# A change to a kernel

A Trainium2 kernel in raw Bass. Each change is traced through the code before it is run; then its result is given, and at the end why.

## The inputs

From the reference program:

~~~python
kernel_name = 'mk_gnn_resnorm_d1_gnn_r8_4b4870'
~~~

The reference program's inputs, by name, type and shape:

~~~text
x: float32 [6250, 128]
src: int32 [200000]
dst: int32 [200000]
edge_type_32: int32 [200000]
node_type_16: int32 [6250]
L0_gnn_Wk: float32 [2, 16, 128, 128]
L0_gnn_Wq: float32 [2, 16, 128, 128]
L0_gnn_Wv: float32 [2, 16, 128, 128]
L0_gnn_Wa: float32 [2, 16, 128, 128]
L0_gnn_Watt: float32 [2, 8, 32, 16, 16]
L0_gnn_Wmsg: float32 [2, 8, 32, 16, 16]
L0_gnn_pri: float32 [2, 8, 32]
L0_gnn_skip: float32 [2, 16]
L0_gnn_ln_g: float32 [2, 128]
L0_gnn_ln_b: float32 [2, 128]
L0_gnn_ff_w: float32 [128, 128]
L0_gnn_ff_b: float32 [128]
~~~

## The kernel

This version passes the check below. Parts that the changes do not touch are left out, as marked.

~~~python
from contextlib import ExitStack
import numpy as np
import concourse.bass as bass
from concourse import mybir
F32 = mybir.dt.float32
BF16 = mybir.dt.bfloat16
I32 = mybir.dt.int32
ALU = mybir.AluOpType
ACT = mybir.ActivationFunctionType
AX = mybir.AxisListType.X
ds = bass.ds
P = 128
N, E, D = 6250, 200000, 128
H, HS, NT, RT, L = 8, 16, 16, 32, 2
# ... lines 15 to 17 left out
CT = 16
QT = CT // 4
# ... lines 20 to 27 left out
REC = D + H
ITEMS = NK + NT - 1
QDUMP = NPAD + P
TP = 8
# ... lines 32 to 34 left out
ONE = 1
# ... lines 36 to 38 left out
assert ET % GT == 0 and FULL == P - 1 and CT * H == P
def program(nc, x, src, dst, etype, ntype, Wk, Wq, Wv, Wa, Watt, Wmsg, pri, skip, ln_g, ln_b, ff_w, ff_b, out):
# ... lines 41 to 58 left out
    part_d = dram("part_d", (EP, REC))
    max_d = dram("max_d", (ET * H, 2))
# ... lines 61 to 71 left out
    before = sb(whole, "before", [P, P])
# ... lines 73 to 125 left out
    with nc.Block() as block:
# ... lines 127 to 129 left out
        def _(pool):
# ... lines 131 to 134 left out
            pool.iota(iota_hp[:], [[1, CT], [0, H]], base=0, channel_multiplier=0,
# ... lines 136 to 221 left out
    turn_ps = ps(st, "turn_ps", [P, 2, 512])
    by_tile = lambda a: a.rearrange("(g t) -> t g", t=GT)
    with nc.Block() as block:
# ... lines 225 to 259 left out
        def _(dve):
            dve.wait_ge(s_load, 64)
            dve.wait_ge(s_i, 1)
            dve.tensor_tensor(local_g[:], rank_g[:], rank_g[:, :, 0:1].broadcast_to([GT, NG, P]), ALU.subtract).then_inc(s_dve, 1)
# ... lines 264 to 276 left out
            dve.tensor_tensor(hot_high[:], lane[0:GT, 0:NK].unsqueeze(1).broadcast_to([GT, NG, NK]),
                              high[:].unsqueeze(2).broadcast_to([GT, NG, NK]), ALU.is_equal)
            dve.tensor_tensor(hot_low[:], lane[0:GT, :].unsqueeze(1).broadcast_to([GT, NG, P]),
                              low[:].unsqueeze(2).broadcast_to([GT, NG, P]), ALU.is_equal).then_inc(s_dve, 1)
            dve.wait_ge(s_span, 48)
            dve.tensor_tensor(move_c[:], span_c[:, 0, 0:1].broadcast_to([NCH, CT]), span_c[:, 0, :], ALU.subtract)
# ... lines 283 to 289 left out
            dve.tensor_tensor(window_bf[:], rank_g[:], base_g[:].unsqueeze(2).broadcast_to([GT, NG, P]), ALU.subtract).then_inc(s_win, 1)
        @block.scalar
        def _(act):
            for g in range(NG):
                act.wait_ge(s_pe, g + 1)
                act.copy(local_c[:, g * GT:(g + 1) * GT], turn_ps[:, g % 2, 0:GT])
                act.copy(row_c[:, g * GT:(g + 1) * GT], turn_ps[:, g % 2, GT:2 * GT]).then_inc(s_act, 1)
        @block.tensor
        def _(pe):
            pe.wait_ge(s_load, 64)
            pe.wait_ge(s_dve, 1)
            for g in range(NG):
                if g >= 2:
                    pe.wait_ge(s_act, g - 1)
                for i, tile in enumerate((local_g, row_g)):
                    last = pe.transpose(turn_ps[:, g % 2, i * GT:(i + 1) * GT], tile[:, g, :], ident[0:GT, 0:GT])
# ... lines 306 to 336 left out
    with nc.Block() as block:
# ... lines 338 to 362 left out
        def _(sp):
# ... lines 364 to 366 left out
            sp.dma_start(types[:, 0:N], ntype.rearrange("(a n) -> a n", a=1).broadcast_to([NT, N])).then_inc(s_load, 16)
# ... lines 368 to 370 left out
        def _(dve):
# ... lines 372 to 407 left out
            dve.tensor_tensor(edges[:, :, 0, :], edges[:, :, 0, :], info[:, :, 0:1].broadcast_to([P, NK, P]), ALU.is_equal)
# ... lines 409 to 448 left out
    def project(tag, source, weight, result, cols, typed=True, sync=None, gpsimd=None):
# ... lines 450 to 458 left out
        with nc.Block() as block:
# ... lines 460 to 473 left out
            def copy_round(act, i):
                act.wait_ge(s_turn, i * U + U)
                act.wait_ge(s_prod, ONE + i * U)
                act.copy(turned[:], stage_ps[:, 0:U, :]).then_inc(s_turned, 1)
            @block.scalar
            def _(act):
                act.sem_inc(s_prod, ONE)
# ... lines 481 to 507 left out
            def _(dve):
                dve.memset(mask[:], 0.0).then_inc(s_free, 3)
                with dve.Fori(0, rounds) as i:
                    for b in range(U):
                        n = i * U + b
                        if not typed:
                            dve.wait_ge(s_prod, ONE + n + 1)
# ... lines 515 to 521 left out
                        dve.wait_ge(s_prod, ONE + n + 1)
# ... lines 523 to 534 left out
    def norm_rows(dve, s, count, s_square, s_root, rows, square, mean, var, finish):
        def wide(a, ks):
            return a[:, ks].unsqueeze(2).broadcast_to([P, ks.stop - ks.start, D])
# ... lines 538 to 560 left out
    with nc.Fori(0, L) as l:
# ... lines 562 to 586 left out
        def load_edge_w(sp):
            for h in range(H):
                sp.dma_start(pri_c[h * HS:(h + 1) * HS, :], pri[ds(l, 1), h, :].broadcast_to([HS, RT])).then_inc(s_ew, 16)
            for i, w in enumerate((Watt, Wmsg)):
                for h in range(H):
                    rows = slice(h * HS, (h + 1) * HS)
                    cols = slice(h * HS % HALF, h * HS % HALF + HS)
                    sp.dma_start(edge_w[rows, i, :, cols], w[ds(l, 1), h, :, :, :].rearrange("a t i o -> i (a t) o")
                                 ).then_inc(s_ew, 16)
            sp.wait_ge(s_ew, 16 * 3 * H)
# ... lines 597 to 616 left out
        with nc.Block() as block:
# ... lines 618 to 628 left out
            def _(pool):
                for s in (s_kc, s_vc):
                    pool.sem_inc(s, ONE)
                with pool.Fori(0, NK // TU) as i:
                    for j in range(TU):
                        pool.wait_ge(s_row, i * TU + j + 1)
                        for q in range(NPC):
                            n = (i * TU + j) * NPC + q
                            pool.wait_ge(s_kc, ONE + (n + 1) * 2)
                            pool.wait_ge(s_vc, ONE + (n + 1) * 2)
# ... lines 639 to 659 left out
            def _(pe):
                pe.wait_ge(s_stage, 1)
                turn(pe, 0)
                with pe.Fori(0, NK // TU) as i:
                    for j in range(TU):
                        n = i * TU + j
                        pe.wait_ge(s_turned, n + 1)
                        for g in range(RT // TG):
# ... lines 668 to 670 left out
                            ts = slice(g // 2 * TP, (g // 2 + 1) * TP)
                            pe.wait_ge(s_scaled, g // 2 + 1)
                            for a, (bank, s, s_copied) in enumerate(((k_ps, s_k, s_kc), (v_ps, s_v, s_vc))):
                                rows = half_of(a, g)
                                if g >= 2:
                                    pe.wait_ge(s_copied, ONE + n * (RT // TG) + g - 1)
                                else:
                                    pe.wait_ge(s_copied, ONE + n * (RT // TG))
                                pe.matmul(bank[:, g % 2, :], kv_t[rows, slot[j], a, :],
                                          edge_w[rows, a, ts, :].rearrange("p t o -> p (t o)"),
# ... lines 681 to 689 left out
            def _(dve):
                dve.wait_ge(s_turn, 1)
                dve.tensor_copy(kv_t[:, 0], kvt_ps[:, 0]).then_inc(s_turned, 1)
                for q in range(NPC):
                    ts = slice(q * TP, (q + 1) * TP)
                    dve.scalar_tensor_tensor(edge_w[:, 0, ts], edge_w[:, 0, ts], HS ** -0.5,
                                             pri_c[:, ts].unsqueeze(2).broadcast_to([P, TP, HALF]), ALU.mult, ALU.mult).then_inc(s_scaled, 1)
# ... lines 697 to 733 left out
        pv = sb(st, "pv", [P, 2, CT, REC])
        sums = sb(st, "sums", [P, 2, CT, REC])
# ... lines 736 to 738 left out
        turn_ps = ps(st, "turn_ps", [P, 4, P])
        sum_ps = ps(st, "sum_ps", [P, 3, 512])
        with nc.Block() as block:
            two = lambda n: [sem(f"e_{n}{b}") for b in range(2)]
            (s_idx, s_q, s_loc, s_flag, s_of, s_to, s_qe, s_kq, s_score, s_turn, s_turned, s_scan, s_below, s_exp,
             s_prob, s_pcol, s_used, s_ends, s_endsd, s_out, s_go) = (two(n) for n in (
                 "idx", "q", "loc", "flag", "of", "to", "qe", "kq", "score", "turn", "turned", "scan", "below",
                 "exp", "prob", "pcol", "used", "ends", "endsd", "out", "go"))
# ... lines 747 to 757 left out
            def _(pool):
                for s in (*s_turn, *s_used, *s_endsd, *s_out, *s_sumc, *(s for quarters in s_pv for s in quarters)):
                    pool.sem_inc(s, ONE)
                with pool.Fori(0, NCH // 2) as i:
                    for b in range(2):
                        pool.wait_ge(s_idx[b], i + 1)
                        pool.sem_inc(s_go[0], 1)
                        for t in range(CT):
                            if t % QT == 0:
                                pool.wait_ge(s_pv[b][t // QT], ONE + i)
                                pool.sem_inc(s_go[0], 1)
                            pool.indirect_dma_start(out=kv_e[:, b, t, :], out_offset=None, in_=table_d,
                                                    in_offset=bass.IndirectOffsetOnAxis(ap=row_s[:, b, t:t + 1], axis=0)
                                                    ).then_inc(s_kv[b][t // QT], 16)
            def kvs(eng, b, q, i):
                eng.wait_ge(s_kv[b][q], l * (NCH // 2 * 16 * QT) + (i + 1) * 16 * QT)
            def load_ranks(sp, c, b, i, first=False):
                if not first:
                    sp.wait_ge(s_qe[b], i * 4)
                sp.dma_start(local_b[:, b, :], loc_d[ds(c, 1), 0, :].broadcast_to([P, CT * P])).then_inc(s_loc[b], 16)
                slow = sp.value_load(slow_r[0:1, ds(c, 1)], min_val=0, max_val=1)
                with sp.If(slow == 0):
                    r = sp.value_load(first_r[0:1, ds(c * CT, 1)], min_val=0, max_val=NPAD)
                    sp.dma_start(q_w[:, b, 0, :], q_d[ds(r, P), :]).then_inc(s_q[b], 16)
                with sp.Else():
                    for t in range(CT):
                        r = sp.value_load(first_r[0:1, ds(c * CT + t, 1)], min_val=0, max_val=NPAD)
                        sp.dma_start(q_w[:, b, t, :], q_d[ds(r, P), :]).then_inc(s_win, 16)
                    sp.wait_ge(s_win, 16 * CT)
                    sp.sem_clear(s_win)
                    sp.sem_inc(s_q[b], 16)
            @block.sync
            def _(sp):
                for b in range(2):
                    load_ranks(sp, b, b, 0, first=True)
                with sp.Fori(0, NCH // 2) as i:
                    for b in range(2):
                        c = i * 2 + b
                        sp.wait_ge(s_turn[b], ONE + i)
                        sp.sem_inc(s_go[1], 1)
                        for d, rows in ((0, fwd_d), (1, rev_d)):
                            sp.dma_start(flag[:, b, d, :], rows[ds(c, 1), :, :].rearrange("a t e -> t (a e)")).then_inc(s_flag[b], 16)
                        load_ranks(sp, c + 2, b, i + 1)
                for b in range(2):
                    sp.wait_ge(s_q[b], (NCH // 2 + 1) * 16)
            def spread_ranks(dve, c, b, i):
                dve.wait_ge(s_loc[b], (i + 1) * 16)
                for q in range(4):
                    dve.tensor_scalar(of_rank[:, b, q * QT:(q + 1) * QT, :].rearrange("p t e -> p (t e)"),
                                      local_b[:, b, q * QT * P:(q + 1) * QT * P], part[:], None, ALU.is_equal).then_inc(s_of[b], 1)
            def place_edges(dve, c, b, i, q):
                dve.wait_ge(s_used[b], ONE + i)
                dve.tensor_tensor(to_rank[:, b, q * QT:(q + 1) * QT], lane[:].unsqueeze(1).broadcast_to([P, QT, P]),
                                  local_c[:, ds(c * CT + q * QT, QT)].unsqueeze(2).broadcast_to([P, QT, P]), ALU.is_equal
                                  ).then_inc(s_to[b], 1)
            @block.vector
            def _(dve):
                for b in range(2):
                    spread_ranks(dve, b, b, 0)
                for q in range(4):
                    place_edges(dve, 0, 0, 0, q)
                with dve.Fori(0, NCH // 2) as i:
                    for b in range(2):
                        c = i * 2 + b
                        for q in range(4):
                            ts = slice(q * QT, (q + 1) * QT)
                            dve.wait_ge(s_qe[b], i * 4 + q + 1)
                            kvs(dve, b, q, i)
                            dve.tensor_tensor(kq[:, ts], kv_e[:, b, ts, 0:D], qe_ps[:, q * QT * D:(q + 1) * QT * D].rearrange(
                                "p (t f) -> p t f", t=QT), ALU.mult).then_inc(s_kq[b], 1)
                            dve.wait_ge(s_kq[b], i * 4 + q + 1)
                            dve.tensor_reduce(score[:, q * QT * H:(q + 1) * QT * H], kq[:, ts].rearrange("p t (h d) -> p (t h) d", h=H),
                                              AX, ALU.add).then_inc(s_score[b], 1)
                            if q in (1, 2):
                                place_edges(dve, c + 1, 1 - b, i + b, 2 * q - 2)
                                place_edges(dve, c + 1, 1 - b, i + b, 2 * q - 1)
                        dve.wait_ge(s_turned[b], i + 1)
                        dve.tensor_tensor_scan(run_max[:], turn_ps[:, 1, :], score_t[:], -BIG, ALU.add, ALU.max).then_inc(s_scan[b], 1)
                        dve.wait_ge(s_scan[b], i * 2 + 1)
                        dve.tensor_tensor_scan(rank_max[:, ::-1], turn_ps[:, 2, ::-1], run_max[:, ::-1], -BIG, ALU.add, ALU.max
                                               ).then_inc(s_scan[b], 1)
# ... lines 839 to 850 stand in the diff
                for b in range(2):
                    act.copy(row_s[:, b, :], row_c[:, b * CT:(b + 1) * CT]).then_inc(s_idx[b], 1)
                with act.Fori(0, NCH // 2) as i:
                    for b in range(2):
                        c = i * 2 + b
                        for q in range(4):
                            kvs(act, b, q, i)
                        act.copy(row_s[:, b, :], row_c[:, ds((c + 2) * CT, CT)]).then_inc(s_idx[b], 1)
                        act.wait_ge(s_turn[b], ONE + i + 1)
                        act.copy(score_t[:], turn_ps[:, 0, :]).then_inc(s_turned[b], 1)
                        act.wait_ge(s_below[b], i + 1)
                        act.activation(prob_t[:], below[:], ACT.Exp).then_inc(s_exp[b], 1)
                        act.wait_ge(s_endsd[b], ONE + i * 16)
                        act.copy(ends_max[:, b, :], rank_max[:, 0:P:P - 1]).then_inc(s_ends[b], 1)
                        act.wait_ge(s_ends[b], i + 1)
                        act.dma_start(ends_d[ds(c, 1), :, :].rearrange("a p k -> p (a k)"), ends_max[:, b, :]).then_inc(s_endsd[b], 16)
                        act.wait_ge(s_prob[b], i + 1)
                        act.wait_ge(s_used[b], ONE + i)
                        act.copy(pv[:, b, :, D:REC], turn_ps[:, 3, :].rearrange("p (t h) -> p t h", t=CT)).then_inc(s_pcol[b], 1)
                        act.wait_ge(s_out[b], ONE + i * 16)
                        for n, (t0, t1) in enumerate(batches):
                            if n == len(batches) - 1:
                                act.wait_ge(s_used[b], ONE + i + 1)
                            elif n % 3 == 2:
                                act.wait_ge(s_sum[2], c + 1)
                            else:
                                act.wait_ge(s_sum[n % 3], c * 2 + n // 3 + 1)
                            last = act.copy(sums[:, b, t0:t1, :], sum_ps[:, n % 3, 0:(t1 - t0) * REC].rearrange("p (t f) -> p t f", f=REC)
                                            ).then_inc(s_sumc[n % 3], 1)
                        for k in range(3):
                            act.wait_ge(s_sumc[k], ONE + c * 2 + 2)
                        act.dma_start(out_d[ds(c, 1), :, :, :].rearrange("a j t f -> j (a t) f"), sums[:, b]).then_inc(s_out[b], 16)
                for b in range(2):
                    act.wait_ge(s_out[b], ONE + NCH // 2 * 16)
                    act.wait_ge(s_endsd[b], ONE + NCH // 2 * 16)
            def spread_q(pe, slow, b, q, i):
                for t in range(q * QT, (q + 1) * QT):
                    rows = q_w[:, b, 0, :] if t == 0 else q_w[:, b, ds(slow * t, 1), :].rearrange("p a f -> p (a f)")
                    last = pe.matmul(qe_ps[:, t * D:(t + 1) * D], of_rank[:, b, t, :], rows, start=True, stop=True)
                last.then_inc(s_qe[b], 1)
            @block.tensor
            def _(pe):
                slow = pe.value_load(slow_r[0:1, 0:1], min_val=0, max_val=1)
                pe.wait_ge(s_q[0], 16)
                pe.wait_ge(s_of[0], 4)
                for q in range(4):
                    spread_q(pe, slow, 0, q, 0)
                with pe.Fori(0, NCH // 2) as i:
                    for b in range(2):
                        c = i * 2 + b
                        slow = pe.value_load(slow_r[0:1, ds(c + 1, 1)], min_val=0, max_val=1)
                        pe.wait_ge(s_q[1 - b], (i + b + 1) * 16)
                        pe.wait_ge(s_of[1 - b], (i + b + 1) * 4)
                        for q in range(3):
                            pe.wait_ge(s_kq[b], i * 4 + q + 1)
                            spread_q(pe, slow, 1 - b, q, i + b)
                        pe.wait_ge(s_score[b], (i + 1) * 4)
                        pe.transpose(turn_ps[:, 0, :], score[:], ident[:])
                        pe.wait_ge(s_flag[b], (i + 1) * 32)
                        for d in range(2):
                            last = pe.matmul(turn_ps[:, 1 + d, :], spread[:], flag[:, b, d, :], start=True, stop=True)
                        last.then_inc(s_turn[b], 1)
                        spread_q(pe, slow, 1 - b, 3, i + b)
                        pe.wait_ge(s_exp[b], i + 1)
                        pe.transpose(turn_ps[:, 3, :], prob_t[:], ident[:]).then_inc(s_prob[b], 1)
                        pe.wait_ge(s_to[b], (i + 1) * 4)
                        pe.wait_ge(s_pcol[b], i + 1)
                        for n, (t0, t1) in enumerate(batches):
                            pe.wait_ge(s_pv[b][(t1 - 1) // QT], ONE + i + 1)
                            pe.wait_ge(s_sumc[n % 3], ONE + c * 2 + n // 3)
                            for t in range(t0, t1):
                                last = pe.matmul(sum_ps[:, n % 3, (t - t0) * REC:(t - t0 + 1) * REC], to_rank[:, b, t, :],
                                                 pv[:, b, t, :], start=True, stop=True)
                            last.then_inc(s_sum[n % 3] if n < len(batches) - 1 else s_used[b], 1)
        st.close()
        st = ExitStack()
        part_f = sb(st, "part_f", [GT, NG, REC])
        part_l = sb(st, "part_l", [GT, NG, REC])
        part_m = sb(st, "part_m", [GT, NG, 2 * H])
        wide = sb(st, "wide", [GT, NG, 4, D])
        cont_b = sb(st, "cont_b", [P, ET])
        through = sb(st, "through", [P, ET])
# ... lines 933 to 940 left out
        with nc.Block() as block:
# ... lines 942 to 950 left out
            def _(sp):
                sp.dma_start(part_f[:], first_rows).then_inc(s_load, 16)
                sp.dma_start(part_m[:], max_d.rearrange("(g t h) k -> t g (h k)", t=GT, h=H)).then_inc(s_load, 16)
                for tile, array in ((cont_b, cont_d), (through, single_d)):
                    sp.dma_start(tile[:], array.rearrange("(a n) -> a n", a=1).broadcast_to([P, ET])).then_inc(s_load, 16)
# ... lines 956 to 985 left out
            def _(dve):
# ... lines 987 to 989 left out
                for g in range(NG):
                    for j, a in enumerate((part_f[:, g, D:REC], part_l[:, g, D:REC], pm[:, g, :, 0], pm[:, g, :, 1])):
                        last = dve.tensor_copy(wide[:, g, j, :].rearrange("t (h d) -> t h d", h=H),
                                               a.unsqueeze(2).broadcast_to([GT, H, HS]))
# ... lines 994 to 1031 left out
                for g in range(NG):
                    dve.wait_ge(s_back, g + 1)
                    dve.tensor_copy(part_f[:, g, 0:D], back_ps[0:GT, g % 2, 0:D])
                    dve.tensor_copy(part_f[:, g, D:REC], back_ps[0:GT, g % 2, D:2 * D:HS]).then_inc(s_rec, 1)
        st.close()
        st = ExitStack()
        agg = sb(st, "agg", [P, NK, REC])
# ... lines 1039 to 1041 left out
        inv = sb(st, "inv", [P, NK, H])
# ... lines 1043 to 1047 left out
        with nc.Block() as block:
# ... lines 1049 to 1051 left out
            def _(sp):
                with sp.Fori(0, NT) as t:
                    sp.dma_start(w_a[:, ds(t, 1), :], Wa.rearrange("l t i o -> i (l t) o")[:, ds(l * NT + t, 1), :]).then_inc(s_w, 16)
                sp.dma_start(skip_b[:], skip[ds(l, 1), :].broadcast_to([P, NT])).then_inc(s_w, 16)
                sp.dma_start(scale_b[:, 0, :], ln_g[ds(l, 1), :].broadcast_to([P, D])).then_inc(s_w, 16)
                sp.dma_start(scale_b[:, 1, :], ln_b[ds(l, 1), :].broadcast_to([P, D])).then_inc(s_w, 16)
# ... lines 1058 to 1068 left out
            def _(dve):
                dve.memset(lin[:], 0.0)
                dve.tensor_tensor(hot[:], lane[:, 0:NT].unsqueeze(1).broadcast_to([P, NK, NT]),
                                  type_c[:].unsqueeze(2).broadcast_to([P, NK, NT]), ALU.is_equal)
# ... lines 1073 to 1077 left out
                dve.tensor_tensor(hot[:], hot[:], skip_b[:].unsqueeze(1).broadcast_to([P, NK, NT]), ALU.mult).then_inc(s_v, 1)
                dve.wait_ge(s_v, 3)
                dve.tensor_reduce(alpha[:], hot[:], AX, ALU.add)
                for g in range(NK // AG):
                    ks = slice(g * AG, (g + 1) * AG)
                    dve.wait_ge(s_agg[g], l * (16 * AG) + 16 * AG)
                    dve.tensor_scalar(inv[:, ks], agg[:, ks, D:REC], 1e-30, None, ALU.max).then_inc(s_v, 1)
# ... lines 1085 to 1087 left out
                    dve.tensor_tensor(inv[:, ks], inv[:, ks], busy_c[:, ks].unsqueeze(2).broadcast_to([P, AG, H]), ALU.mult).then_inc(s_v, 1)
                    dve.wait_ge(s_v, 6 + g * 3)
                    dve.tensor_tensor(hag[:, ks].rearrange("p k (h d) -> p k h d", h=H),
                                      agg[:, ks, 0:D].rearrange("p k (h d) -> p k h d", h=H),
                                      inv[:, ks].unsqueeze(3).broadcast_to([P, AG, H, HS]), ALU.mult)
        project("pa", hag, w_a, lin, D)
        with nc.Block() as block:
# ... lines 1095 to 1102 left out
            def _(dve):
                for n, ks in enumerate(HALVES):
# ... lines 1105 to 1114 left out
                    dve.tensor_tensor(lin[:, ks], lin[:, ks],
                                      alpha[:, ks].unsqueeze(2).broadcast_to([P, ks.stop - ks.start, D]), ALU.mult).then_inc(s_v, 1)
                    dve.wait_ge(s_v, c + 5)
                    dve.tensor_tensor(h_sb[:, ks], lin[:, ks], h_sb[:, ks], ALU.add).then_inc(s_v, 1)
                def scale_shift(ks, count):
                    over_k = lambda a: a.unsqueeze(1).broadcast_to([P, ks.stop - ks.start, D])
# ... lines 1121 to 1134 left out
    with nc.Block() as block:
        s_w = sem("f_w")
        @block.sync
        def _(sp):
            sp.dma_start(w_f[:], ff_w).then_inc(s_w, 16)
            sp.dma_start(b_f[:], ff_b.rearrange("(a d) -> a d", a=1).broadcast_to([P, D])).then_inc(s_w, 16)
# ... lines 1141 to 1152 left out
    with nc.Block() as block:
# ... lines 1154 to 1159 left out
        def _(dve):
            for n, ks in enumerate(HALVES):
                dve.tensor_tensor(y[:, ks], y[:, ks], x_s[:, ks], ALU.add).then_inc(s_v, 1)
                dve.wait_ge(s_v, 2 * n + 1)
                dve.tensor_tensor(y[:, ks], y[:, ks], b_f[:].unsqueeze(1).broadcast_to([P, ks.stop - ks.start, D]), ALU.add).then_inc(s_v, 1)
# ... lines 1165 to 1193 left out
~~~

## The check

Each version is built for the chip and then run in the instruction-level simulator with its race detector on. The run must end, and the outputs must be finite and agree with the reference within bounds. A version can fail by a data race, a semaphore race, a deadlock, NaN or inf, wrong values, a read of memory that it has not written, or a refusal by the build. The simulator fills memory that was never written with NaN and refuses most reads of bytes that still belong to an earlier tile.

## Change 1, to the kernel above

~~~diff
--- before.py
+++ after.py
@@ -839,12 +839,14 @@
                         dve.wait_ge(s_scan[b], i * 2 + 2)
                         dve.tensor_tensor(below[:], score_t[:], rank_max[:], ALU.subtract).then_inc(s_below[b], 1)
                         spread_ranks(dve, c + 2, b, i + 1)
-                        dve.wait_ge(s_pcol[b], i + 1)
+                        dve.wait_ge(s_used[b], ONE + i)
+                        dve.wait_ge(s_prob[b], i + 1)
                         for q in range(4):
                             ts = slice(q * QT, (q + 1) * QT)
+                            prob = turn_ps[:, 3, q * QT * H:(q + 1) * QT * H].rearrange("p (t h) -> p t h", t=QT)
                             dve.tensor_tensor(pv[:, b, ts, 0:D].rearrange("p t (h d) -> p t h d", h=H),
                                               kv_e[:, b, ts, D:2 * D].rearrange("p t (h d) -> p t h d", h=H),
-                                              pv[:, b, ts, D:REC].unsqueeze(3).broadcast_to([P, QT, H, HS]),
+                                              prob.unsqueeze(3).broadcast_to([P, QT, H, HS]),
                                               ALU.mult).then_inc(s_pv[b][q], 1)
             @block.scalar
             def _(act):
~~~

### Trace

1. The diff, in order.
   - DVE's `wait_ge(s_pcol[b], i + 1)` goes. `wait_ge(s_used[b], ONE + i)` and `wait_ge(s_prob[b], i + 1)` take its place.
   - A new view `prob` covers `turn_ps[:, 3, q*32:(q+1)*32]` (QT = 4, H = 8), shaped [P, 4, 8].
   - The second input of the four `pv` multiplies becomes `prob` in PSUM instead of `pv[:, b, ts, D:REC]` in SBUF. Output `pv[..., 0:D]`, input `kv_e` and `s_pv[b][q]` stay.

2. Is the operand legal? One tensor input lies in PSUM and one in SBUF. The Trainium skill (PSUM) allows VectorE at most one tensor input from PSUM. With HS = 16, both inputs and the output are [P, 4, 8, 16]. The four q slices are columns 0–31, 32–63, 64–95 and 96–127, and all stay in slot 3. Closed.

3. Who writes slot 3 before the read? PE does: `pe.transpose(turn_ps[:, 3, :], prob_t[:], ident[:]).then_inc(s_prob[b], 1)`. At i = 0, b = 0, DVE waits for 1 and the first transpose gives 1. A middle trip i = 5 waits for 6, its sixth. The last trip waits for NCH // 2. The increment sits on the transpose itself, so the data is there.

4. Can DVE overwrite `pv[:, b, :, 0:D]` while old matmuls read it? `pool.sem_inc(s, ONE)` seeds `s_used` with 1, and PE adds 1 on the last matmul of each trip. The wait `ONE + i` is 1 at i = 0, 2 at i = 1 and 6 at i = 5, each meaning that the previous use of buffer b is over. ACT's writes to D:REC are disjoint from DVE's writes to 0:D. Closed by the new `s_used` wait.

5. Can PE overwrite slot 3 under DVE? Before its sums PE waits `s_pv[b][(t1 - 1) // QT]` at `ONE + i + 1`. The last batch must reach t = 15, so it waits on quarter 3. DVE's queue is strict FIFO and the quarter-3 increment is its last read. The next write into `turn_ps`, the score transpose of the following b, stands after those waits. Closed.

6. Did the removed wait protect anything else?
   - ACT's copy of `rank_max` to `ends_max` comes before `s_pcol`. DVE's next scan writes `rank_max`, but first waits the next `s_turned`. ACT gives that only after its own `act.wait_ge(s_ends[b], i + 1)`, so the copy has completed.
   - `below` is read by Exp, which precedes `s_exp` and `s_prob`; DVE now waits for `s_prob`.
   - PE still waits `s_pcol[b]` before reading column block D:REC.
   - Pool refills `kv_e` on `s_pv`, still incremented by its readers.

   No cycle appears: `s_prob` needs `s_exp`, which needs `s_below`, and DVE issues that before the new wait.

7. What does ACT do at the same moment? It has `act.wait_ge(s_prob[b], i + 1)`, `act.wait_ge(s_used[b], ONE + i)`, then `act.copy(pv[:, b, :, D:REC], turn_ps[:, 3, :]...)`. DVE now has the same two conditions and then reads `turn_ps[:, 3, ...]`. Is there an edge between them? ACT's copy increments only `s_pcol`, which DVE no longer waits for. DVE's multiply increments only `s_pv`, which ACT does not wait for before its copy. Neither order is enforced.

8. Do they share a bank? If `ps` defaults to fp32, as PSUM scan operands suggest, `turn_ps` [P, 4, P] takes 4 × 128 × 4 = 2048 bytes per partition. In any case both engines read the same bytes of slot 3 on all four quadrants, so bank layout does not matter. The Trainium skill (PSUM) states that ScalarE and VectorE on one bank × quadrant at once raise `PSUM_COLLISION`, reads against reads included, and that colliding readers mostly get wrong data.

9. Did the previous code keep them apart? `s_turned` put the score copy before the scans, `s_below` and `s_exp` put the scans before slot 3 was filled, and `s_pcol` put ACT's copy before DVE's multiply, which then read only SBUF. The change opens the pair in every trip: at i = 0, b = 0 both are released by `s_prob[0]` = 1. DVE may first be busy in `spread_ranks`, and ACT waits `s_ends` and issues a DMA, so real overlap depends on timing, but a missing edge does not.

10. Weighing. Arithmetic, counts, shapes and overwrites close. The remaining fault is the unordered ACT and DVE access to slot 3 of `turn_ps`. Both are reads, so it counts only as a bank conflict, not as a classic race; the check names such conflicts. The forecast is a PSUM bank conflict between `act.copy(pv...)` and the first multiplies. If read pairs are not reported, nothing else found would stop a pass.

Verdict before the run: it fails with a data race (chance of passing: 36 in 100).

### Result

The version failed with a data race.

~~~text
PsumBankConflict: PSUM bank conflict (core 0): Activation READ(turn_ps_) and the earlier DVE READ(turn_ps_) both use PSUM bank 4, partitions 0-31, and nothing orders them: the earlier instruction is DVE instruction #700 and engine Activation is only synchronized with DVE instructions through #692.
Prior Instruction I-5680 : DVE TensorTensor out=[dt.float32@pv_set+1632:[[4352, 128], [136, 4], [1, 128]]] in=[dt.float32@kv_e_set+3200:[[8192, 128], [256, 4], [1, 128]], dt.float32@turn_ps__set+480:[[512, 128], [1, 32], [0, 16]]] op=AluOpType.mult  update:S[e_pv03]++1
Current Instruction I-5806 : ACT TensorCopy wait:S[e_used0]>=R[Activation_tmp_5763] out=[dt.float32@pv_set+128:[[4352, 128], [136, 16], [1, 8]]] in=[dt.float32@turn_ps__set+384:[[512, 128], [1, 128]]]  update:S[e_pcol0]++1
~~~

## Trying a fix

Steps 7 and 8 found it: DVE #700, a first-trip `pv` multiply updating `e_pv03`, and ACT's `e_pcol0` copy share bank 4 unordered; ACT knows DVE only through #692. Making ACT await `s_pv[b][3]` supplies the edge and keeps DVE independent of that copy.

~~~diff
--- before.py
+++ after.py
@@ -869,4 +869,5 @@
                         act.wait_ge(s_prob[b], i + 1)
                         act.wait_ge(s_used[b], ONE + i)
+                        act.wait_ge(s_pv[b][3], ONE + i + 1)
                         act.copy(pv[:, b, :, D:REC], turn_ps[:, 3, :].rearrange("p (t h) -> p t h", t=CT)).then_inc(s_pcol[b], 1)
                         act.wait_ge(s_out[b], ONE + i * 16)
~~~

ACT's copy now follows the fourth multiply of the same trip and buffer, and with it all four reads of slot 3. The count is one seed plus i + 1 updates. No cycle forms: those multiplies need `s_prob` and the previous `s_used`, neither of which needs this copy. PE still awaits both readers before rewriting the bank. The next `s_pv` update follows `s_pcol` through PE, so it cannot race this wait. Left-out lines are the remaining risk. Chance of passing: 93 in 100.

The patched version passed the check.

The pass confirms the added order between the two readers of slot 3; the patched version was not run on a chip. The patch cures the fault and keeps the PSUM operand. It gives up the overlap of PE's first sums with the later multiplies, since `s_pcol` now follows all four. A DVE wait on `s_pcol` before its multiplies was another place. The message names no trip, so "first-trip" is an inference.

## Why change 1 failed

The deciding rule is on the Trainium skill's PSUM page and in the message: two engines on one bank and quadrant need an order, reads included. Before the change, DVE's wait on `s_pcol` put its multiplies behind ACT's copy. The page measures `PSUM_COLLISION` and mostly wrong data for colliding ScalarE and VectorE reads. A chip is therefore harmed whenever the two overlap in time; how often is not run.

The trace in hindsight. Step 7 decided it, by finding no edge between ACT's copy and DVE's multiplies; step 8 supplied the read-against-read rule, and step 9 showed that `s_pcol` had protected the earlier code. One clause of step 10 is false: the check as printed lists a data race but does not name PSUM bank conflicts. That does not change the verdict. Step 10 forecast a conflict with the first multiplies; they are unordered against the copy as well, and the message names the fourth. Step 8 guessed fp32 for `turn_ps`, whose default is left out, but did not lean on it; the printed row of 512 elements is fp32 and fits its 2048 bytes. Step 10's doubt whether read pairs are reported is settled: they are. The patched version passed, so no second fault showed behind this one.

To carry over. When an operand moves from an SBUF copy to its PSUM source, look for every other engine that reads or writes that bank and quadrant, and require an edge between the two accesses, even where both are reads. A wait that seems to guard only the copy's data may be that edge.
